# A change to a kernel

A Trainium2 kernel in raw Bass. Each change is traced through the code before it is run; then its result is given, and at the end why.

## The inputs

From the reference program:

~~~python
kernel_name = 'mk_macaron_d2_jaxref_r4_6ea76e'
~~~

The reference program's inputs, by name, type and shape:

~~~text
L0_attn_x: float32 [8, 1024, 256]
L0_attn_w_qkv: float32 [256, 768]
L0_attn_w_out: float32 [256, 256]
L0_attn_b_out: float32 [256]
L0_ffn_Wr: float32 [256, 8]
L0_ffn_br: float32 [8]
L0_ffn_W_up: float32 [4, 256, 682]
L0_ffn_b_up: float32 [4, 682]
L0_ffn_W_down: float32 [8, 682, 256]
L0_ffn_b_down: float32 [8, 256]
L1_attn_ln_gamma: float32 [256]
L1_attn_ln_beta: float32 [256]
L1_attn_in_proj_w: float32 [1024, 256]
L1_attn_conv_w: float32 [512, 1, 4]
L1_attn_conv_b: float32 [512]
L1_attn_x_proj_w: float32 [96, 512]
L1_attn_dt_proj_w: float32 [512, 64]
L1_attn_dt_proj_b: float32 [512]
L1_attn_A_log: float32 [512, 16]
L1_attn_D: float32 [512]
L1_attn_out_proj_w: float32 [256, 512]
L1_ffn_W_r: float32 [256, 256]
L1_ffn_W_k: float32 [256, 256]
L1_ffn_W_v: float32 [256, 256]
L1_ffn_mu_r: float32 [256]
L1_ffn_mu_k: float32 [256]
~~~

## The kernel

This version passes the check below. Parts that the changes do not touch are left out, as marked.

~~~python
import concourse.bass as bass
from concourse import mybir
from contextlib import ExitStack
fp32 = mybir.dt.float32
bf16 = mybir.dt.bfloat16
i32 = mybir.dt.int32
ACT = mybir.ActivationFunctionType
ALU = mybir.AluOpType
AX = mybir.AxisListType
P = 128
B, L, D = 8, 1024, 256
N_TOK = B * L
LT = L // P
DH = D // P
TILES = N_TOK // P
BANK = 512
# ... lines 17 to 26 left out
class Link:
    def __init__(self, eng, sem):
        self.eng, self.sem, self.base, self.n = eng, sem, 0, 0
    def at(self, base):
# ... lines 31 to 40 left out
class Pool_:
# ... lines 42 to 48 left out
    def sb(self, name, shape, dt=fp32):
        return self.ctx.enter_context(self.nc.sbuf_tensor(f"{self.stage}_{name}", shape, dt))
    def ps(self, name, shape, dt=fp32):
        return self.ctx.enter_context(self.nc.psum_tensor(f"{self.stage}_{name}", shape, dt))
    def sem(self, name):
        self.all_sems.append(self.nc.alloc_semaphore(f"{self.stage}_{name}"))
# ... lines 55 to 64 left out
        ins = dve.bn_aggr(mv[:, t, :], stats[:, t, :])
# ... lines 66 to 71 left out
        ins = dve.tensor_scalar(xn[:, t, :], x[:, t, :], mv[:, t, 0:1], rstd[:, t:t + 1],
                                ALU.subtract, ALU.mult)
# ... lines 74 to 90 left out
def moe_router(nc, tag, x_in, x_out, xn_dram, Wr, br, consts, logit, front):
    with ExitStack() as ctx:
        a = Pool_(nc, ctx, tag)
        NX, NO, NN, NPS = 5, 4, 3, 8
# ... lines 95 to 105 left out
        ps = [a.ps(f"ps{k}", [P, BANK]) for k in range(NPS)]
# ... lines 107 to 124 left out
        def bank(b, kind, k):
            return ps[order_of[(b, kind, k)] % NPS]
        with nc.Block() as block:
# ... lines 128 to 215 left out
            def _(pe):
# ... lines 217 to 248 left out
                for i, (b, kind, k) in enumerate(USES):
                    if i >= NPS:
                        released(*USES[i - NPS])
                    if kind == "o":
                        heads(ps[i % NPS], b, k)
                    elif kind == "t":
                        turn(ps[i % NPS], b, k)
                    else:
                        if b == 0:
                            pe.wait_ge(wr_loaded, 32)
                        logits(ps[i % NPS], b)
# ... lines 260 to 314 left out
def moe_choose(nc, tag, xn_dram, st_dram, consts, logit, slots):
    with ExitStack() as ctx:
# ... lines 317 to 325 left out
        S = a.sb("S", [P, E, TILES])
# ... lines 327 to 351 left out
        psV = a.ps("psV", [P, 4, P])
        psC = a.ps("psC", [P, 8])
        psI = a.ps("psI", [P, 2, NH_])
        psO = a.ps("psO", [P, E, NLO, 2])
# ... lines 356 to 490 left out
def moe_ffn(nc, tag, x_out, xn_dram, Wup, bup, Wdown, bdown, consts, slots):
# ... lines 492 to 494 left out
    with ExitStack() as ctx:
# ... lines 496 to 505 left out
        psT = [a.ps(f"psT{k}", [P, BANK]) for k in range(2)]
        psU = [a.ps(f"psU{k}", [P, BANK]) for k in range(4)]
        psD = [a.ps(f"psD{k}", [P, BANK]) for k in range(2)]
# ... lines 509 to 646 left out
NH, HD = 16, 16
GH = 4
GROUPS = B * NH // GH
HG = NH // GH
AUG = 2 * HD
PARTS = 3
QREP = (3, 2, 1)
SK = 6 * HD
def qkv(nc, tag, x_in, qs, ks, vs, Wqkv, consts):
    with ExitStack() as ctx:
# ... lines 657 to 669 left out
        part = [[a.sb(f"part{u}_{k}", [P, BANK], bf16) for k in range(PARTS)] for u in range(NPT)]
        rest = [a.sb(f"rest{u}", [P, BANK]) for u in range(NPT)]
        va = [a.sb(f"va{u}", [P, HG, LT, GH, AUG]) for u in range(2)]
        psT = [a.ps(f"psT{k}", [P, BANK]) for k in range(2)]
        psQ = [a.ps(f"psQ{k}", [P, BANK]) for k in range(4)]
        psV = [a.ps(f"psV{k}", [P, BANK]) for k in range(2)]
# ... lines 676 to 683 left out
        with nc.Block() as block:
            @block.sync
            def _(sp):
# ... lines 687 to 693 left out
                for b in range(B):
# ... lines 695 to 697 left out
                    for c in range(QP):
# ... lines 699 to 701 left out
                        for k in range(PARTS):
# ... lines 703 to 707 left out
                for u in range(NPT):
                    sp.wait_ge(part_stored[u], 16 * PARTS * len(range(u, B * QP, NPT)))
# ... lines 710 to 712 left out
            def _(act):
# ... lines 714 to 719 left out
                def first(n):
                    u = n % NPT
                    act.wait_ge(q_ready, n + 1)
                    if n >= NPT:
                        act.wait_ge(part_stored[u], 16 * PARTS * (n // NPT))
# ... lines 725 to 788 left out
                    for c in range(LT // 2):
                        if 4 * b + c >= 2:
                            pe.wait_ge(v_copied, 4 * b + c - 1)
                        for j in range(2):
                            t = 2 * c + j
                            for h in range(DH):
                                ins = pe.matmul(psV[c % 2][:, j * D:(j + 1) * D], xT[b % 2][:, h, t * P:(t + 1) * P],
                                                w[:, h, 2 * D:3 * D], start=(h == 0), stop=(h == DH - 1))
                        ins.then_inc(v_ready, 1)
            @block.vector
            def _(dve):
                dve.wait_ge(fills_ready, 3)
                def stat(b, t):
                    if t == 0:
                        dve.wait_ge(x_loaded[b % NX], 16 * (b // NX + 1))
                        if b:
                            dve.wait_ge(stats_ready, b)
                    dve.bn_stats(stats[:, t, :], xt[b % NX][:, t, :]).then_inc(bn_ready, 1)
                def gathered(b):
                    dve.wait_ge(bn_ready, LT * (b + 1))
                    if b >= 2:
                        dve.wait_ge(xn_ready, b - 1)
                    for t in range(LT):
                        ins = dve.bn_aggr(mv[b % 2][:, t, :], stats[:, t, :])
                    ins.then_inc(stats_ready, 1)
                def normed(b):
                    dve.wait_ge(rstd_ready, b + 1)
                    dve.wait_ge(stats_ready, b + 1)
                    if b >= 2:
                        dve.wait_ge(psT_ready, 4 * (b - 1))
                    for t in range(LT):
                        ins = dve.tensor_scalar(xn[b % 2][:, t, :], xt[b % NX][:, t, :], mv[b % 2][:, t, 0:1],
                                                rstd[b % 2][:, t:t + 1], ALU.subtract, ALU.mult)
                    ins.then_inc(xn_ready, 1)
                for b in range(2):
                    for t in range(LT):
                        stat(b, t)
                    gathered(b)
                    normed(b)
                for b in range(B):
                    for c in range(QP):
                        n = b * QP + c
                        dve.wait_ge(part1, n + 1)
                        if n >= NPT:
                            dve.wait_ge(part3, n - NPT + 1)
                        dve.tensor_tensor(rest[n % NPT][:, :], psQ[n % 4][:, :], part[n % NPT][0][:, :],
                                          ALU.subtract).then_inc(rest1, 1)
                        if b + 2 < B:
                            stat(b + 2, c)
                    if b + 2 < B:
                        gathered(b + 2)
                    if b >= 2:
                        dve.wait_ge(v_stored[b % 2], 16 * (b // 2))
                    for c in range(LT // 2):
                        dve.wait_ge(v_ready, 4 * b + c + 1)
                        for g in range(HG):
                            ins = dve.tensor_copy(
                                va[b % 2][:, g, 2 * c:2 * c + 2, :, 0:HD],
                                psV[c % 2][:, :].rearrange("p (j g h d) -> p g j h d", j=2, g=HG, d=HD)[:, g])
                        ins.then_inc(v_copied, 1)
                    if b + 2 < B:
                        normed(b + 2)
def attention(nc, tag, qs, ks, vs, oT, rdd, consts):
    with ExitStack() as ctx:
        a = Pool_(nc, ctx, tag)
        identb = a.sb("identb", [P, P], bf16)
        later = a.sb("later", [P, L])
        qst = [a.sb(f"qst{u}", [P, GH, L], bf16) for u in range(HG)]
        kst = [a.sb(f"kst{u}", [P, GH, L], bf16) for u in range(HG)]
        va = [a.sb(f"va{u}", [P, LT, GH, AUG]) for u in range(HG)]
        NW = 4
        wt = [a.sb(f"wt{k}", [P, GH, BANK]) for k in range(NW)]
        masked = [a.sb(f"masked{k}", [P, L]) for k in range(2)]
        mx = [a.sb(f"mx{k}", [P, GH * LT]) for k in range(2)]
        mrest = a.sb("mrest", [P, GH * LT])
        mp = a.sb("mp", [P, PARTS, GH * LT], bf16)
        mT = a.sb("mT", [PARTS * GH * LT, P], bf16)
        NO = 3
        oS = [a.sb(f"oS{u}", [P, L]) for u in range(NO)]
        den = [a.sb(f"den{u}", [GH * LT, P]) for u in range(2)]
# ... lines 869 to 875 stand in the diff
        consts_loaded, ones_ready = a.sem("consts_loaded"), a.sem("ones_ready")
        loaded = a.sems("loaded", HG)
        m_ready, m_used, mp_ready, m_loaded = (a.sem(n) for n in ("m_ready", "m_used", "mp_ready", "m_loaded"))
        e_ready, w_ready, sel_ready, w_used = (a.sem(n) for n in ("e_ready", "w_ready", "sel_ready", "w_used"))
        o_copied, r_ready = a.sem("o_copied"), a.sem("r_ready")
        den_loaded, rden_stored, rd_loaded = a.sems("den_loaded"), a.sems("rden_stored"), a.sems("rd_loaded")
        on_ready, o_stored = a.sem("on_ready"), a.sems("o_stored")
        d_step = a.sem("d_step")
        ORDER = [(0, 0), (0, 3), (0, 1), (0, 2), (1, 0), (1, 7), (1, 1), (1, 6), (1, 2), (1, 5), (1, 3), (1, 4)]
        UNITS = [(kt, max(h * BANK, kt * P), (h + 1) * BANK) for h, kt in ORDER]
        NU = len(UNITS)
        DIAGS = [n for n, (kt, q0, _) in enumerate(UNITS) if q0 == kt * P]
        FIRSTS, LASTS = (0, 4), (3, NU - 1)
        SHARES = [[(x, c) for x in range(0, GH, c)] for c in (max(1, min(GH, BANK // (q1 - q0))) for _, q0, q1 in UNITS)]
        BEFORE = [sum(len(h) for h in SHARES[:n]) for n in range(NU + 1)]
        NS_ = BEFORE[NU]
        TILES_M = [(x, j) for j in reversed(range(LT)) for x in range(GH)]
        N_M = len(TILES_M)
        LAG = 2
        INV_AT = 24
        PARTS_AT = 2
        def use_of(g, k):
            return (N_M + 1) * g + k - (1 if g and k < PARTS_AT else 0)
        def use_of_parts(g):
            return (N_M + 1) * g + N_M + (PARTS_AT if g < GROUPS - 1 else 0)
# ... lines 901 to 909 stand in the diff
        def cost(u):
            return (TILES_M[uses[u][1]][1] + 1) * P + START if uses[u][1] < N_M else 0
        for s in range(-1, GROUPS * NS_):
            if s >= 0:
                n, _, c = SLOTS[s % NS_]
                done += c * (UNITS[n][2] - UNITS[n][1]) * per_group / columns
            while k < N_USES and work + cost(k) <= done + AHEAD * per_group:
                work += cost(k)
                k += 1
            upto.append(k)
        upto[-1] = N_USES
        def slots_to(k):
            return NS_ * (k // NU) + BEFORE[k % NU]
        def sel_count(g, n):
            return len(DIAGS) * g + sum(d <= n for d in DIAGS)
        with nc.Block() as block:
            @block.sync
            def _(sp):
                sp.dma_start(identb[:, :], consts["identb"]).then_inc(consts_loaded, 16)
                sp.dma_start(later[:, :], consts["later_row"]).then_inc(consts_loaded, 16)
                def load(g):
                    b, hg = g // HG, g % HG
                    heads = slice(hg * GH * HD, (hg + 1) * GH * HD)
                    if g >= HG:
                        sp.wait_ge(w_used, NU * (g - HG + 1))
                    row = 0
                    for p, rep in enumerate(QREP):
                        for r in range(rep):
                            for dst, src, which in ((qst, qs, p), (kst, ks, r)):
                                v = src[:, which, heads, :].rearrange("b (x d) t -> b d x t", d=HD)[b]
                                sp.dma_start(dst[hg][row:row + HD, :, :], v).then_inc(loaded[hg], 16)
                            row += HD
                    sp.dma_start(va[hg][:, :, :, :].rearrange("p t h a -> p (t h a)"), vs[:, hg][b]).then_inc(loaded[hg], 16)
                def maxima(g):
                    n = GH * LT
                    sp.wait_ge(m_used, use_of_parts(g) + 1)
                    for p in range(PARTS):
                        sp.dma_start(qst[g % HG][SK + p:SK + p + 1, :, :].rearrange("o x (j t) -> o (x j) t", t=P),
                                     mT[p * n:(p + 1) * n, :]).then_inc(m_loaded, 16)
                def sums(g):
                    u = g % 2
                    sp.wait_ge(o_copied, 2 * (g + 1))
                    if g >= 2:
                        sp.wait_ge(r_ready, g - 1)
                    for x in range(GH):
                        row = AUG * x + HD
                        sp.dma_start(den[u][LT * x:LT * (x + 1), :],
                                     oS[g % NO][row:row + 1, :].rearrange("o (j t) -> o j t", t=P)).then_inc(den_loaded[u], 16)
                def store_inverse(g):
                    u = g % 2
                    sp.wait_ge(r_ready, g + 1)
                    sp.dma_start(rdd.rearrange("g x (j t) -> g (x j) t", t=P)[g], rden[u][:, :]).then_inc(rden_stored[u], 16)
                def load_inverse(g):
                    u = g % 2
                    sp.wait_ge(rden_stored[u], 16 * (g // 2 + 1))
                    if g >= 2:
                        sp.wait_ge(on_ready, 4 * (g - 1))
                    for x in range(GH):
                        sp.dma_start(rd[u][AUG * x:AUG * x + HD, :],
                                     rdd[g][x:x + 1, :].broadcast_to([HD, L])).then_inc(rd_loaded[u], 16)
                def store(g):
                    u, hg = g % 2, g % HG
                    sp.wait_ge(on_ready, 4 * (g + 1))
                    for x in range(GH):
                        sp.dma_start(oT[g // HG][(hg * GH + x) * HD:(hg * GH + x + 1) * HD, :],
                                     on[u][AUG * x:AUG * x + HD, :]).then_inc(o_stored[u], 16)
                for g in range(HG - 1):
                    load(g)
                maxima(0)
                sp.wait_ge(ones_ready, HG + 2)
                for g in range(GROUPS + 2):
                    if 1 <= g <= GROUPS:
                        sums(g - 1)
                    if g + HG - 1 < GROUPS:
                        load(g + HG - 1)
                    if 1 <= g <= GROUPS:
                        store_inverse(g - 1)
                    if 2 <= g:
                        store(g - 2)
                    if g + 1 < GROUPS:
                        maxima(g + 1)
                    if 1 <= g <= GROUPS:
                        load_inverse(g - 1)
                for u in range(2):
                    sp.wait_ge(o_stored[u], 16 * GH * GROUPS // 2)
            @block.gpsimd
            def _(pool):
                for u in range(HG):
                    pool.memset(kst[u][SK:SK + 32, :, :], 1.0).then_inc(ones_ready, 1)
                pool.wait_ge(ones_ready, HG)
                for u in range(2):
                    pool.memset(rd[u][:, :], 0.0).then_inc(ones_ready, 1)
                pool.wait_ge(ones_ready, HG + 2)
                def output(g, c):
                    u, cols = g % 2, slice(c * L // 4, (c + 1) * L // 4)
                    if c == 0:
                        pool.wait_ge(rd_loaded[u], 16 * GH * (g // 2 + 1))
                        if g >= 2:
                            pool.wait_ge(o_stored[u], 16 * GH * (g // 2))
                    pool.tensor_tensor(on[u][:, cols], oS[g % NO][:, cols], rd[u][:, cols], ALU.mult).then_inc(on_ready, 1)
                for g in range(GROUPS + 2):
                    for i, n in enumerate(DIAGS):
                        if g < GROUPS:
                            k = NU * g + n
                            pool.wait_ge(w_ready, slots_to(k) + len(SHARES[n]))
                            w = wt[k % NW][:, :, 0:P]
                            pool.affine_select(w, w, [[0, GH], [1, P]], ALU.is_ge, 0.0, base=0,
                                               channel_multiplier=-1).then_inc(sel_ready, 1)
                        if g >= 2 and i < 4:
                            output(g - 2, i)
            @block.scalar
            def _(act):
                def copy_o(g, h):
                    act.wait_ge(w_used, NU * g + LASTS[h] + 1)
                    if g >= NO and h == 0:
                        act.wait_ge(on_ready, 4 * (g - NO + 1))
                    act.copy(oS[g % NO][:, h * BANK:(h + 1) * BANK], psO[:, :]).then_inc(o_copied, 1)
                for k in range(GROUPS * NU):
                    g, n = k // NU, k % NU
                    _, q0, q1 = UNITS[n]
                    if k >= NW:
                        act.wait_ge(w_used, k - NW + 1)
                    for i, (x, c) in enumerate(SHARES[n]):
                        s = slots_to(k) + i
                        act.wait_ge(e_ready, s + 1)
                        act.activation(wt[k % NW][:, x:x + c, 0:q1 - q0],
                                       psE[s % NE][:, 0:c * (q1 - q0)].rearrange("p (x q) -> p x q", x=c), ACT.Exp,
                                       scale=HD ** -0.5).then_inc(w_ready, 1)
                    if k >= LAG and (k - LAG) % NU in LASTS:
                        copy_o((k - LAG) // NU, LASTS.index((k - LAG) % NU))
                copy_o(GROUPS - 1, 1)
            @block.vector
            def _(dve):
                link = Link(dve, d_step)
                dve.wait_ge(consts_loaded, 32)
# ... lines 1045 to 1052 stand in the diff
                    link.at(3 * g)
                    dve.wait_ge(m_used, u + 1)
                    link.step(dve.tensor_scalar(mp[:, 0, :], m[:, :], -1.0, None, ALU.mult))
                    link.step(dve.scalar_tensor_tensor(mrest[:, :], m[:, :], -1.0, mp[:, 0, :], ALU.mult, ALU.subtract))
                    link.step(dve.tensor_copy(mp[:, 1, :], mrest[:, :]))
                    dve.tensor_tensor(mp[:, 2, :], mrest[:, :], mp[:, 1, :], ALU.subtract).then_inc(mp_ready, 1)
                def transposed(g, u):
# ... lines 1060 to 1066 stand in the diff
                    if g >= 2:
                        dve.wait_ge(rden_stored[u], 16 * (g // 2))
                    dve.reciprocal(rden[u][:, :], den[u][:, :]).then_inc(r_ready, 1)
                for u in range(N_USES):
                    g, k = uses[u]
                    if k < N_M:
                        maximum(g, k, u)
                        if k == N_M - 1:
                            negated(g, u)
                        if k == INV_AT and g >= 2:
                            inverse(g - 2)
                    else:
                        transposed(g, u)
                inverse(GROUPS - 2)
                inverse(GROUPS - 1)
            @block.tensor
            def _(pe):
                def maximum(g, k, u):
# ... lines 1085 to 1101 stand in the diff
                        g, k = uses[u]
                        if k < N_M:
                            maximum(g, k, u)
                        else:
                            parts(g, u)
                def score(k, i):
                    g, n = k // NU, k % NU
                    (kt, q0, q1), (x0, c), s = UNITS[n], SHARES[n][i], slots_to(k) + i
                    if s >= NE:
                        pe.wait_ge(w_ready, s - NE + 1)
                    for x in range(c):
                        ins = pe.matmul(psE[s % NE][:, x * (q1 - q0):(x + 1) * (q1 - q0)],
                                        kst[g % HG][0:SK + PARTS, x0 + x, kt * P:(kt + 1) * P],
                                        qst[g % HG][0:SK + PARTS, x0 + x, q0:q1], start=True, stop=True)
                    ins.then_inc(e_ready, 1)
                    maxima(s)
                def values(k):
                    g, n = k // NU, k % NU
                    kt, q0, q1 = UNITS[n]
                    if n in DIAGS:
                        pe.wait_ge(sel_ready, sel_count(g, n))
                    else:
                        pe.wait_ge(w_ready, slots_to(k) + len(SHARES[n]))
                    if n in FIRSTS and k:
                        pe.wait_ge(o_copied, 2 * g + FIRSTS.index(n))
                    for x in range(GH):
                        ins = pe.matmul(psO[AUG * x:AUG * (x + 1), q0 % BANK:q0 % BANK + q1 - q0], va[g % HG][:, kt, x, :],
                                        wt[k % NW][:, x, 0:q1 - q0], start=(n in FIRSTS), stop=(n in LASTS))
                    ins.then_inc(w_used, 1)
                LOADS = 16 * (2 * sum(QREP) + 1)
                pe.wait_ge(consts_loaded, 32)
                pe.wait_ge(ones_ready, HG + 2)
                maxima(-1)
                for k in range(GROUPS * NU):
                    if k % NU == 0:
                        pe.wait_ge(m_loaded, 16 * PARTS * (k // NU + 1))
                    shares = SHARES[k % NU]
                    early = (k - LAG) % NU not in FIRSTS
                    for i in range(len(shares)):
                        score(k, i)
                        if k >= LAG and i == (len(shares) // 2 if early else len(shares) - 1):
                            values(k - LAG)
                for k in range(GROUPS * NU - LAG, GROUPS * NU):
                    values(k)
def channel_mix(nc, tag, x_in, x_out, WrT, WkT, WvT, mu, consts):
    with ExitStack() as ctx:
        a = Pool_(nc, ctx, tag)
        ident = a.sb("ident", [P, P])
        wr, wk, wv = (a.sb(n, [P, DH, D]) for n in ("wr", "wk", "wv"))
        mus = a.sb("mus", [P, 2, DH])
        omu = a.sb("omu", [P, 2, DH])
        neg_half = a.sb("neg_half", [P, LT])
        NX, NPS = 5, 8
        xt = [a.sb(f"xt{u}", [P, LT, D]) for u in range(NX)]
        xn = [a.sb(f"xn{u}", [P, LT, D]) for u in range(2)]
        xT = [a.sb(f"xT{u}", [P, DH, 1 + L]) for u in range(2)]
        stats = a.sb("stats", [P, LT, 6])
        mv = [a.sb(f"mv{u}", [P, LT, 2]) for u in range(2)]
        veps = a.sb("veps", [P, LT])
        rstd = [a.sb(f"rstd{u}", [P, LT]) for u in range(2)]
        before = a.sb("before", [P, 2, DH, L])
        mix = [a.sb(f"mix{u}", [P, 2, DH, L]) for u in range(2)]
        kr = [a.sb(f"kr{c}", [P, BANK]) for c in range(4)]
        ka = a.sb("ka", [P, DH, L])
        sg = a.sb("sg", [P, LT // 2, BANK])
        y = a.sb("y", [P, LT // 2, BANK])
        xo = [a.sb(f"xo{u}", [P, LT // 2, BANK]) for u in range(2)]
        ps = [a.ps(f"ps{k}", [P, BANK]) for k in range(NPS)]
        w_loaded, mu_loaded, ident_loaded = a.sem("w_loaded"), a.sem("mu_loaded"), a.sem("ident_loaded")
        omu_ready, zeros_ready = a.sem("omu_ready"), a.sem("zeros_ready")
        x_loaded, xo_stored = a.sems("x_loaded", NX), a.sems("xo_stored")
        bn_ready, stats_ready, veps_ready, rstd_ready = (a.sem(n) for n in ("bn_ready", "stats_ready", "veps_ready", "rstd_ready"))
        xn_ready, t_ready, xT_ready = a.sem("xn_ready"), a.sem("t_ready"), a.sem("xT_ready")
        before_ready, mix_ready = a.sem("before_ready"), a.sem("mix_ready")
        k_ready, kr_ready, ka_ready = a.sem("k_ready"), a.sem("kr_ready"), a.sem("ka_ready")
        r_ready, sg_ready, v_ready, y_ready = a.sem("r_ready"), a.sem("sg_ready"), a.sem("v_ready"), a.sem("y_ready")
        xo_ready = a.sem("xo_ready")
        USES = [(b, "t", k) for b in range(2) for k in range(4)]
        for b_ in range(B):
            for kind, b in (("k", b_), ("t", b_ + 2), ("r", b_), ("v", b_)):
                USES += [(b, kind, k) for k in range(4) if b < B]
        order_of = {use: i for i, use in enumerate(USES)}
        def bank(b, kind, k):
            return ps[order_of[(b, kind, k)] % NPS]
        with nc.Block() as block:
# ... lines 1187 to 1337 left out
            def _(pe):
# ... lines 1339 to 1361 left out
                for i, (b, kind, k) in enumerate(USES):
                    dst = ps[i % NPS]
# ... lines 1364 to 1385 left out
def mamba_inputs(nc, tag, x_in, x_res, dd, dud, bcd, ucd, zsd, w, consts):
    with ExitStack() as ctx:
# ... lines 1388 to 1395 left out
        at = 2 * DH
        tap = lambda j, k: vec[:, at + j * TAPS + k:at + j * TAPS + k + 1]
        conv_b = lambda j: vec[:, at + IT_ * TAPS + j:at + IT_ * TAPS + j + 1]
        dt_b = lambda j: vec[:, at + IT_ * (TAPS + 1) + j:at + IT_ * (TAPS + 1) + j + 1]
        NX, NCV, NPS, NDU = 3, 3, 4, 3
# ... lines 1401 to 1417 left out
        ps = [a.ps(f"ps{k}", [P, L]) for k in range(NPS)]
# ... lines 1419 to 1441 left out
        def place(b, kind, j):
            return order_of[(b, kind, j)] % NPS
        with nc.Block() as block:
# ... lines 1445 to 1542 left out
            def _(act):
                def turned(b, h):
# ... lines 1545 to 1547 left out
                    act.activation(hT[b % 2][:, h, :], ps[place(b, "t", h)][:, :], ACT.Identity,
                                   scale=gamma(h), bias=beta(h)).then_inc(hT_ready, 1)
                def tap_last(b, j):
# ... lines 1551 to 1554 left out
                    act.activation(cv[n % NCV][:, :], ps[place(b, "u", j)][:, :], ACT.Identity,
# ... lines 1556 to 1563 left out
                def silu_z(b, j):
# ... lines 1565 to 1567 left out
                    act.activation(zs[j][:, :], ps[place(b, "z", j)][:, :], ACT.Silu).then_inc(zs_ready, 1)
                def x_dbl(b):
# ... lines 1570 to 1573 left out
                    act.copy(xd[:, :], ps[place(b, "xp", 0)][0:XR, :]).then_inc(xd_ready, 1)
                def absolute(b, j):
# ... lines 1576 to 1579 left out
                    act.activation(dl[b % 2][j][:, :], ps[place(b, "dt", j)][:, :], ACT.Abs, bias=dt_b(j)).then_inc(ab_ready, 1)
# ... lines 1581 to 1623 left out
            def _(dve):
# ... lines 1625 to 1654 left out
                def convolved(b, j):
                    n = IT_ * b + j
                    dve.wait_ge(c0_ready, n + 1)
                    for i, k in enumerate(range(TAPS - 2, -1, -1)):
# ... lines 1659 to 1663 left out
                        ins = dve.scalar_tensor_tensor(cv[n % NCV][:, back:], ps[place(b, "u", j)][:, 0:L - back], tap(j, k),
                                                       cv[n % NCV][:, back:], ALU.mult, ALU.add)
                        ins.then_inc(c_step if k else cv_ready, 1)
                def positive(b, j):
# ... lines 1668 to 1670 left out
                    dve.tensor_scalar(pos[j][:, :], ps[place(b, "dt", j)][:, :], dt_b(j), 0.0, ALU.add,
# ... lines 1672 to 1701 left out
            def _(pe):
# ... lines 1703 to 1740 left out
                for i, (b, kind, j) in enumerate(USES):
                    if i >= NPS:
                        released(USES[i - NPS])
                    dst = ps[i % NPS]
# ... lines 1745 to 1754 left out
def mamba_scan(nc, tag, dd, dud, bcd, yd, w_alog, consts):
# ... lines 1756 to 1760 left out
    with ExitStack() as ctx:
# ... lines 1762 to 1775 left out
        psB = [a.ps(f"psB{k}", [P, L]) for k in range(3)]
        psY = a.ps("psY", [P, L])
# ... lines 1778 to 1786 left out
        def place(n, u):
# ... lines 1788 to 1800 left out
        def order(last):
            out = []
            for k in range(UPB):
                out.append(("unit", k))
                if k in TURN_AT and not (last and TURN_AT[k] in (0, IT_)):
                    out.append(("turn", TURN_AT[k]))
# ... lines 1807 to 1813 left out
        with nc.Block() as block:
# ... lines 1815 to 1855 left out
            def _(act):
# ... lines 1857 to 1863 left out
                def block_(n, c, u):
                    ins = act.activation(diag[:, place(n, u), c, :], ident[:, :], ACT.Copy, scale=bt[u][:, c, n:n + 1])
# ... lines 1866 to 1916 left out
            def _(pe):
# ... lines 1918 to 1929 left out
                def unit(k, s, u, j):
                    g, r = k % SU // NB, k % NB
                    for c in range(NC):
                        for m in range(NB):
                            ins = pe.matmul(psB[s][DG * m:DG * (m + 1), c * P:(c + 1) * P],
                                            duT[j % 2][:, c, DG * r:DG * (r + 1)],
                                            diag[:, place(NB * g + m, u), c, :], start=True, stop=True)
# ... lines 1937 to 1947 left out
                def step(b, u, last):
                    uses = order(last)
                    before = order(False)
                    for i, (kind, x) in enumerate(uses):
                        s = (i + 2) % 3
                        was, y = uses[i - 3] if i >= 3 else before[i - 3]
# ... lines 1954 to 2011 left out
def mamba_mix(nc, tag, x_res, yd, ucd, zsd, w_outT, d_vec, x_out, WrT, WkT, WvT, mu, consts):
    with ExitStack() as ctx:
# ... lines 2014 to 2021 left out
        NX, NPS = 4, 8
# ... lines 2023 to 2032 left out
        before = a.sb("before", [P, 2, DH, L])
# ... lines 2034 to 2039 left out
        ps = [a.ps(f"ps{k}", [P, BANK]) for k in range(NPS)]
# ... lines 2041 to 2059 left out
        def bank(b, kind, k):
            return ps[order_of[(b, kind, k)] % NPS]
        with nc.Block() as block:
# ... lines 2063 to 2240 left out
            def _(pe):
# ... lines 2242 to 2272 left out
                for i, (b, kind, k) in enumerate(USES):
                    dst = ps[i % NPS]
# ... lines 2275 to 2335 left out
def build(nc, x, out, w, c):
    def dram(name, shape, dt=fp32):
# ... lines 2338 to 2341 left out
    qs, ks = dram("qs", [B, PARTS, D, L], bf16), dram("ks", [B, PARTS, D, L], bf16)
    vs = dram("vs", [B, HG, P, LT * GH * AUG])
    oT = dram("oT", [B, D, L])
    rdd = dram("rdd", [GROUPS, GH, L])
# ... lines 2346 to 2366 left out
        return nc.dram_tensor(name, a.shape, mybir.dt.from_np(a.dtype), kind="ExternalInput").ap()
# ... lines 2368 to 2373 left out
~~~

## The check

Each version is built for the chip and then run in the instruction-level simulator with its race detector on. The run must end, and the outputs must be finite and agree with the reference within bounds. A version can fail by a data race, a semaphore race, a deadlock, NaN or inf, wrong values, a read of memory that it has not written, or a refusal by the build. The simulator fills memory that was never written with NaN and refuses most reads of bytes that still belong to an earlier tile.

## Change 1, to the kernel above

~~~diff
--- before.py
+++ after.py
@@ -869,7 +869,7 @@
         rden = [a.sb(f"rden{u}", [GH * LT, P]) for u in range(2)]
         rd = [a.sb(f"rd{u}", [P, L]) for u in range(2)]
         on = [a.sb(f"on{u}", [P, L]) for u in range(2)]
-        psM = [a.ps(f"psM{k}", [P, 2 * BANK]) for k in range(2)]
+        psM = a.ps("psM", [P, 4 * BANK])
         NE = 3
         psE = [a.ps(f"psE{k}", [P, BANK]) for k in range(NE)]
         psO = a.ps("psO", [P, BANK])
@@ -901,9 +901,17 @@
         uses = {use_of(g, k): (g, k) for g in range(GROUPS) for k in range(N_M)}
         uses.update({use_of_parts(g): (g, N_M) for g in range(GROUPS)})
         N_USES = len(uses)
+        place, free, holder, at = [], [], [0] * 4, 0
+        for u in range(N_USES):
+            n = 2 if uses[u][1] < N_M and TILES_M[uses[u][1]][1] * P >= BANK else 1
+            at = (at + n - 1) // n * n % 4
+            place.append(at * BANK)
+            free.append(max(holder[at:at + n]))
+            holder[at:at + n] = [u + 1] * n
+            at += n
         AHEAD = 1.3
         SLOTS = [(n, x, c) for n in range(NU) for x, c in SHARES[n]]
-        START = 235
+        START = 76
         per_group = sum(j * P + P + START for _, j in TILES_M)
         columns = sum(GH * (q1 - q0) for _, q0, q1 in UNITS)
         upto, done, k, work = [], 0, 0, 0
@@ -1045,8 +1053,10 @@
                 def maximum(g, k, u):
                     x, j = TILES_M[k]
                     w = (j + 1) * P
+                    if u >= 2:
+                        dve.wait_ge(m_used, u - 1)
                     dve.wait_ge(m_ready, u + 1)
-                    dve.tensor_tensor_reduce(masked[u % 2][:, 0:w], psM[u % 2][:, 0:w], later[:, L - w:], 1.0, -3e38,
+                    dve.tensor_tensor_reduce(masked[u % 2][:, 0:w], psM[:, place[u]:place[u] + w], later[:, L - w:], 1.0, -3e38,
                                              ALU.add, ALU.max, mx[g % 2][:, x * LT + j:x * LT + j + 1]).then_inc(m_used, 1)
                 def negated(g, u):
                     m = mx[g % 2]
@@ -1060,7 +1070,7 @@
                     dve.wait_ge(m_ready, u + 1)
                     if g:
                         dve.wait_ge(m_loaded, 16 * PARTS * g)
-                    dve.tensor_copy(mT[:, :], psM[u % 2][0:PARTS * GH * LT, 0:P]).then_inc(m_used, 1)
+                    dve.tensor_copy(mT[:, :], psM[0:PARTS * GH * LT, place[u]:place[u] + P]).then_inc(m_used, 1)
                 def inverse(g):
                     u = g % 2
                     dve.wait_ge(den_loaded[u], 16 * GH * (g // 2 + 1))
@@ -1085,17 +1095,17 @@
                     x, j = TILES_M[k]
                     if k == 0:
                         pe.wait_ge(loaded[g % HG], LOADS * (g // HG + 1))
-                    if u >= 2:
-                        pe.wait_ge(m_used, u - 1)
+                    if free[u]:
+                        pe.wait_ge(m_used, free[u])
                     for c in range(0, (j + 1) * P, BANK):
                         r = min(BANK, (j + 1) * P - c)
-                        ins = pe.matmul(psM[u % 2][:, c:c + r], qst[g % HG][0:SK, x, j * P:(j + 1) * P],
+                        ins = pe.matmul(psM[:, place[u] + c:place[u] + c + r], qst[g % HG][0:SK, x, j * P:(j + 1) * P],
                                         kst[g % HG][0:SK, x, c:c + r], start=True, stop=True)
                     ins.then_inc(m_ready, 1)
                 def parts(g, u):
                     pe.wait_ge(mp_ready, g + 1)
-                    pe.wait_ge(m_used, u - 1)
-                    pe.matmul(psM[u % 2][0:PARTS * GH * LT, 0:P], mp[:, :, :].rearrange("p k n -> p (k n)"),
+                    pe.wait_ge(m_used, free[u])
+                    pe.matmul(psM[0:PARTS * GH * LT, place[u]:place[u] + P], mp[:, :, :].rearrange("p k n -> p (k n)"),
                               identb[:, :], start=True, stop=True).then_inc(m_ready, 1)
                 def maxima(s):
                     for u in range(upto[s], upto[s + 1]) if s >= 0 else range(upto[0]):
~~~

### Trace

1. The hunks, in order.
 - PSUM: `psM` changes from two tensors of 2 banks each to one `[P, 4 * BANK]` tensor.
 - Tables: new `place`, `free`, `holder`, `at` are built per use. `START` goes from 235 to 76, which moves `upto`.
 - DVE `maximum`: adds `dve.wait_ge(m_used, u - 1)` for `u >= 2` and reads `psM` at `place[u]`.
 - DVE `transposed`: reads `psM` at `place[u]`.
 - PE `maximum` and `parts`: write at `place[u]` and wait for `m_used >= free[u]` in place of `u - 1`.

2. PSUM space. `psM` is 4 x 2 KiB, `psE` 3 banks, `psO` 1 bank: 8 banks, exactly as the two 2-bank tensors took. `4 * BANK` elements give 8 KiB per partition for `psM`, so the 16 KiB are filled and not exceeded.

3. Use numbering. `GH = 4`, `LT = 8`, so `N_M = 32` and `GROUPS = 32`. Uses 0..31 are (0, k). (1,0) is 33-1 = 32, (1,1) is 33, parts(0) is 32+2 = 34, (1,2) is 35. The last parts is 33*31+32 = 1055. The keys are 0..1055 without gaps, so `uses[u]` exists for each `u`. For a parts use, `uses[u][1] < N_M` is false and `TILES_M` is not indexed.

4. Placement, by hand. Uses 0..15 have j = 7..4, `j * P >= 512`, n = 2: banks 0-1, 2-3, 0-1 and so on, with `free` 0, 0, 1, 2, 3. Uses 16..31 have j = 3..0. The widest is j = 3 with 512 columns, exactly one bank, n = 1. Use 16: `at` is 4 % 4 = 0, free = 15 (use 14). Use 17: bank 1, free 15. Uses 18, 19: banks 2, 3, free 16. Use 20: bank 0, free 17. Use 31: bank 3.

5. The wrap to the next group. Use 32, n = 2: `at` 4 becomes 0, holders 29 and 30, free 30. Use 33: banks 2-3, free 32. Use 34 (parts): bank 0, free 33. Use 35, n = 2: `at` 1 rounds to 2, free 34. Use 36: `at` 4 becomes 0, holders 35 and 33, free 35. Could a pair straddle the end? With `at` = 3 and n = 2, 4//2*2 = 4, % 4 = 0, so no: `at + n` never exceeds 4. The slice assignment keeps `holder` at four entries.

6. Does one matmul cross a bank? `place[u]` is a multiple of 512, `c` is 0 or 512, `r` at most 512. Each output stays in one bank, and c = 512 occurs only for j >= 4, which own a pair. Each is `start=True, stop=True`, so clearing written-bits over a bank harms no open group.

7. Could PE write a bank that DVE still reads? `m_used` is incremented only by the DVE reads of `psM`, once per use in order of `u`, and the Trainium skill's PSUM page says the VectorE queue is strict FIFO. `m_used >= v + 1` thus means the read of use v is complete. `free[u]` is the largest v + 1 over the banks taken, and any older holder of a bank was already waited for by its successor. The same page says that only the same bank with the same quadrant collides; PE and DVE are now always in different banks or ordered. `if free[u]` skips only uses 0 and 1 (both first users). `parts` starts at use 34 with free 33.

8. DVE's scratch `masked[u % 2]`. Formerly `m_ready >= u + 1` implied `m_used >= u - 1`, since PE waited for it. Now use 16 implies only 15 through PE and use 17 also 15, where 16 is needed. Is the write over use 15's output still ordered? The added `dve.wait_ge(m_used, u - 1)` gives 16 for u = 17, so use 15 is complete. That closes it for every u, since a transposed use between writes no `masked`.

9. Other orderings that rested on PE's old wait.
 - `mx[g % 2]`: `negated(g)` has its own `m_used >= u + 1`. The overwrite by group g+2 comes after transposed(g), whose `m_ready` follows PE's `mp_ready >= g + 1`, itself after the whole chain in negated(g).
 - `mp`: rewritten in negated(g+1), after transposed(g) waited for the matmul that reads it.
 - `mT`: `m_loaded >= 48 * g` is kept.
 - `rden`: has its `rden_stored` wait, and `den` its `den_loaded` wait.
 None needs `m_used >= u - 1` on PE. Lines inside `Link` are left out but are unchanged.

10. Consumers of `m_used` on SP: `use_of_parts(g) + 1`. Numbering is unchanged, so the value still names the `mT` copy.

11. `START`: can PE reach group g before parts(g) was issued? `per_group` = 4*(36*128 + 8*76) = 20864. Through parts(g), work is (g+1)*20864 plus two tiles of 1024+76, 2200, so 1.105 groups beyond g. Before slot g*NS_, `done` is g groups and 1.3*20864 = 27123 is allowed. 23064 fits. The last group needs 32.0 against 31 + 1.3. `upto[-1] = N_USES` closes the rest.

12. Too early the other way? `maximum(g', 0)` comes when `done` is near g' - 1.25 groups, thus in group g'-2. Its `loaded` needs `load(g')`, which needs `w_used` through group g'-4 and SP's sums(g'-4): both behind PE's position. SP's earlier load_inverse(g'-5) needs DVE's inverse at use (g'-3, 24), already issued.

13. `inverse(g-2)` at use (g, 24): work through it is 18720 + 332 = 19052, or 0.913 group, so it comes at about g - 0.39, well into group g-1. PE has by then issued the values of group g-2, so `o_copied` can reach 2(g-1). SP's maxima(g-1), which comes before that sums, needs parts(g-1), an earlier use. No cycle.

14. PE blocked on `free[u]`: always at most `u`, hence only on uses issued earlier; use 35 waits 34, which is maximum(1,1), use 33, processed by DVE before transposed(0). parts at use 34 needs `mp_ready`, from negated after use 31. The added DVE wait targets DVE's own earlier instructions, so it cannot hang.

15. Operands. The `tensor_tensor_reduce` has one PSUM input over two contiguous banks at most, as before; the `tensor_copy` reads 96 partitions from partition 0. `place`, `free`, `holder` and `at` do not clash with any printed name in `attention`; `link.at` is an attribute.

16. Weighing: the riskiest new access is PE's write into a bank recycled across unequal-width uses, closed by `pe.wait_ge(m_used, free[u])`. Next is the `masked` reuse, closed by the added DVE wait. Nothing found breaks values or progress; the forecast is a pass.

Verdict before the run: it passes the check (chance of passing: 93 in 100).

### Result

The version passed the check. It also gave the right result on a Trainium2 chip.

## Why change 1 passed

A near version failed with a data race:

~~~text
RaceCondition: Single-core race (core 0)
WRITE(a2_masked1) without proper synchronization with prior op WRITE(a2_masked1) which is DVE instruction #976, but this WRITE is only synchronized with DVE instructions through #975.
[cut]
~~~

From that version to this one:

~~~diff
--- before.py
+++ after.py
@@ -1054,4 +1054,6 @@
                     x, j = TILES_M[k]
                     w = (j + 1) * P
+                    if u >= 2:
+                        dve.wait_ge(m_used, u - 1)
                     dve.wait_ge(m_ready, u + 1)
                     dve.tensor_tensor_reduce(masked[u % 2][:, 0:w], psM[:, place[u]:place[u] + w], later[:, L - w:], 1.0, -3e38,
~~~

The easiest place to break is the scratch `masked[u % 2]`, whose every second write lands on the same buffer. Before the change, PE's `pe.wait_ge(m_used, u - 1)` ahead of each maximum matmul gave DVE, through `m_ready >= u + 1`, the completion of use u - 2.

The new PE wait is `free[u]`, which follows banks instead. Uses 14 and 15 hold bank pairs 0-1 and 2-3. Uses 16 and 17 are one bank wide, in banks 0 and 1, both with `free` 15. Use 17 writes `masked[1]` over use 15's output and needs `m_used >= 16`, but PE vouches only for 15. The added `dve.wait_ge(m_used, u - 1)` supplies 16.

The near version lacks just that wait. Its message names two DVE writes of `a2_masked1`, with synchronization through #975 where #976 is needed. One count short fits uses 15 and 17, the likely pair. The rule, from the message, is that a rewrite by DVE must be synchronized with the completion of DVE's own earlier write.

The PSUM reuse stays right through `pe.wait_ge(m_used, free[u])`, since `free` is the highest holder of the banks taken.

The trace in hindsight. Step 8 decided it: it computed that use 17 gets 15 through PE where 16 is needed, and closed this with the added DVE wait, which is what the near version's message confirms. Recounted and holding: `free` 15, 15, 16, 16, 17 for uses 16 to 20; 30, 32, 33, 34, 35 for uses 32 to 36; `per_group` 20864; 23064 against 27123; 19052 for use (g, 24). Step 9 leaned on left-out `Link` lines, unchanged by the diff. The pass settles, for the simulator, the progress arguments of steps 11 to 14; the chip's right result was a separate run. The near version on a chip: not run.

To carry over. When a producer's wait is loosened from use order to bank ownership, recount what each consumer gained through it, above all for scratch buffers rotated on another period, such as `masked[u % 2]`, and check that an explicit wait replaces what was lost.
